# A change to a kernel

A Trainium2 kernel in raw Bass. Each change is traced through the code before it is run; then its result is given, and at the end why.

## The inputs

From the reference program:

~~~python
kernel_name = 'mk_seq_postln_d1_jaxref_r8_9eb48a'
~~~

The reference program's inputs, by name, type and shape:

~~~text
L0_attn_hidden_states: float32 [16, 256, 256]
L0_attn_qkv_w: float32 [6144, 256]
L0_attn_out_w: float32 [256, 2048]
L0_attn_gate_w: float32 [2048, 256]
L0_attn_norm_w: float32 [2048]
L0_ffn_gate_w: float32 [256, 64]
L0_ffn_bias: float32 [64]
L0_ffn_w_gate: float32 [64, 256, 96]
L0_ffn_w_up: float32 [64, 256, 96]
L0_ffn_w_down: float32 [64, 96, 256]
L0_ffn_ws_gate: float32 [256, 96]
L0_ffn_ws_up: float32 [256, 96]
L0_ffn_ws_down: float32 [96, 256]
~~~

## The kernel

This version passes the check below. Parts that the changes do not touch are left out, as marked.

~~~python
import concourse.bass as bass
from concourse import mybir
from contextlib import ExitStack
F32 = mybir.dt.float32
F16 = mybir.dt.float16
U32 = mybir.dt.uint32
ALU = mybir.AluOpType
ACT = mybir.ActivationFunctionType
P = 128
SEQS, T, HID = 16, 256, 256
TOK = SEQS * T
HEADS, HD = 32, 64
INNER = HEADS * HD
QH = 4
NQ = HEADS // QH
STEPS = SEQS * NQ
NT = T // P
NC = HID // P
QW, GW, OW = NC * 3 * 256, NC * 256, 2 * HID
PREP = QW + GW + OW
W_SCALE = 1024.0
EPS = 1e-5
EXP, TOPK, GROUPS, TOPG, FF = 64, 6, 8, 4, 96
CAP = 2 * ((2 * 128) * TOPK // EXP)
ROUTE_SCALE = 2.5
# ... lines 26 to 38 stand in the diff
def wait_apart(eng, passed, *waits):
    for sem, v in waits:
        wait(eng, sem, v)
    eng.sem_inc(passed, 1)
class Chain:
    def __init__(self, eng, sem, before, passed=None):
        self.eng, self.sem, self.before, self.n, self.passed = eng, sem, before, 0, passed
    def link(self, instruction):
        self.n += 1
        instruction.then_inc(self.sem, 1)
        if self.passed is None:
            self.eng.wait_ge(self.sem, self.before + self.n)
# ... lines 51 to 63 stand in the diff
        def sem(name):
            return ctx.enter_context(nc.semaphore(name))
        W = sb("W", [P, 2 * NQ * (QW + GW)], F16)
        Wv = W[:, :].rearrange("p (s q n) -> p s q n", s=2, q=NQ)
        Wo = sb("Wo", [P, 2, NQ, OW], F16)
        stage = sb("stage", [P, 2, PREP])
        D = sb("D", [P, NQ, QH * T])
        nw = sb("nw", [P, HEADS // 2])
        xs = sb("xs", [P, NC * T])
        xh = sb("xh", [P, 2 * NC * T], F16)
        xl = sb("xl", [P, 2 * NC * T], F16)
# ... lines 75 to 83 left out
        S = sb("S", [P, QH, T + P])
# ... lines 85 to 87 left out
        sq = sb("sq", [P, 2 * T])
        acc = sb("acc", [P, 2 * T])
        o32 = sb("o32", [P, NT, HID])
        z = sb("z", [P, NT, HID])
# ... lines 92 to 98 stand in the diff
        nmr = sb("nmr", [P, 2, FIN])
        frs = sb("frs", [P, 2, FIN])
        fmv = sb("fmv", [P, 2, FIN, 2])
        xr = sb("xr", [P, NT, ROW])
        x1T = sb("x1T", [P, NC, T])
        wr = sb("wr", [P, NC, EXP])
        wsh = sb("wsh", [P, NC, 2 * FF])
        wsd = sb("wsd", [FF, HID])
        b2 = sb("b2", [P, NT, EXP])
        ident = sb("ident", [P, P])
        triu = sb("triu", [P, T], F16)
        triu32 = sb("triu32", [P, T])
# ... lines 111 to 129 left out
        cumb = sb("cumb", [EXP, T + CAP])
        carry = sb("carry", [EXP, 1])
        vals = sb("vals", [EXP, CAP])
        found = sb("found", [EXP, CAP], U32)
# ... lines 134 to 153 stand in the diff
        W32 = W[:, :].bitcast(F32)
        ring = [W32[:, r * PAIR_W:(r + 1) * PAIR_W] for r in range(RING)]
# ... lines 156 to 163 stand in the diff
        pT, pH, pDn = [pQ, pG], [pK, pS0], [pV, pS1]
        s_dve_passed, s_pool_passed = sem("s_dve_passed"), sem("s_pool_passed")
# ... lines 166 to 176 stand in the diff
        s_xn = sem("s_xn")
        s_q, s_k, s_v, s_g = sem("s_q"), sem("s_k"), sem("s_v"), sem("s_g")
        s_qe, s_ke, s_ve, s_ge = sem("s_qe"), sem("s_ke"), sem("s_ve"), sem("s_ge")
        s_ql = sem("s_ql")
        s_q2 = sem("s_q2")
        s_k2 = sem("s_k2")
        s_S = sem("s_S")
# ... lines 184 to 206 left out
        s_zero = sem("s_zero")
        s_ids, s_idp, s_idx = sem("s_ids"), sem("s_idp"), sem("s_idx")
        s_slots = sem("s_slots")
        s_gcol = sem("s_gcol")
        s_ring = [sem(f"s_ring{i}") for i in range(RING)]
        s_gath = [sem(f"s_gath{i}") for i in range(4)]
# ... lines 213 to 221 stand in the diff
        def has(g):
            return not isinstance(g, int) or 0 <= g < STEPS
        def sequences(eng, step):
            for q in range(NQ):
# ... lines 226 to 231 left out
        def behind(b):
            return not (isinstance(b, int) and b == 0)
        @block.sync
# ... lines 235 to 260 stand in the diff
                    ahead = (b + 1) % SEQS
                    sp.dma_start(xs[:, :].rearrange("p (c n) -> p c n", c=NC),
                                 xT_t[bass.ds(ahead, 1)].rearrange("o p c n -> (o p) c n")).then_inc(s_xin, 16)
                sp.wait_ge(s_z, b)
                sp.dma_start(xn[:, :, :], x_t[bass.ds(b - 1, 1)].rearrange("o p t n -> (o p) t n")).then_inc(s_xn, 16)
                sp.wait_ge(s_bs, b + 1)
                sp.dma_start(base_t[bass.ds(b - 1, 1)].rearrange("o p t n -> (o p) t n"), bs[:, :, :]).then_inc(s_base, 16)
                sp.wait_ge(s_w, b)
                sp.dma_start(rows_t[bass.ds(b - 1, 1)].rearrange("o p t n -> (o p) t n"), xr[:, :, :]).then_inc(s_rows, 16)
            with sp.Fori(1, SEQS) as b:
                sequence(b)
            def load_pair(p, r):
                one = bass.ds(p, 1)
                sp.dma_start(ring[r][:, 0:4 * NC * FF], w_experts[one].rearrange("o p n -> (o p) n")).then_inc(s_ring[r], 16)
                sp.dma_start(ring[r][0:FF, 4 * NC * FF:PAIR_W], w_down[one].rearrange("o p n -> (o p) n")).then_inc(s_ring[r], 16)
            sp.wait_ge(s_g, STEPS)
            for r in range(RING):
                load_pair(r, r)
            sequence(SEQS)
            with sp.Fori(1, PAIRS // RING) as i:
# ... lines 281 to 300 stand in the diff
                for i, (a, m) in enumerate(terms):
                    last = nc.tensor.matmul(dst, a, m, start=(i == 0), stop=(i == len(terms) - 1), **kw)
                return last
            PASSES = [(0, 0), (1, 0), (0, 1)]
            def tokens(b, part, c, t0, n):
                at = (b % 2) * (NC * T) + (c * T + t0)
                return (xh, xl)[part][:, bass.ds(at, n)]
            def weights(part, q, col, n):
                return Wv[:, part, q, col:col + n]
            def transposed(b, q, bank, cols):
                for u in range(2):
                    last = group(bank[:, u * T:(u + 1) * T],
# ... lines 313 to 338 stand in the diff
                    pe.wait_ge(s_k2, h + 1)
                    wait(pe, s_Sm, 2 * h)
                else:
# ... lines 342 to 349 left out
            def attention(q, h):
                pe.wait_ge(s_Sm, 2 * h + 2)
                pe.wait_ge(s_ve, h + 1)
                wait(pe, s_sq, h)
# ... lines 354 to 363 left out
            def output(b, q, h):
                pe.wait_ge(s_yl, h + 1)
                if q == 0:
                    wait(pe, s_oe, b)
# ... lines 368 to 375 left out
            def piece(b, q, h):
                if q in (1, 2, 3, 4, 5, 6):
                    wait(pe, s_sq, h)
# ... lines 379 to 407 left out
                if q == 6:
# ... lines 409 to 411 left out
                    nc.tensor.matmul(pC[0:EXP, P:T], mask[:, 1, :], triu[:, 0:P], start=False, stop=True).then_inc(s_cum, 1)
            def bank_of_attention(b, q):
                if behind(b) and q == 6:
                    pe.wait_ge(s_bs, b + 1)
                elif behind(b) and q >= 2:
# ... lines 417 to 422 stand in the diff
                if has(g):
                    project_q(b, q, g)
                    project_k(b, q, g)
# ... lines 426 to 433 left out
                if has(g - 2):
                    output(b, (q - 2) % NQ, g - 2)
                if has(g - 1):
# ... lines 437 to 448 stand in the diff
                for c in range(NC):
                    last = nc.tensor.transpose(pT[r % 2][:, c * P:c * P + BANDS], xg[:, r, c * P:(c + 1) * P],
                                               ident[0:BANDS, 0:BANDS])
                last.then_inc(s_mT, 1)
            def gate_up(p, r):
                pe.wait_ge(s_xgT, p + 1)
                pe.wait_ge(s_ring[r], 32 * (p // 4 + 1) if isinstance(p, int) else p * 8 + (32 - 8 * r))
                wait(pe, s_mh, p - 1)
# ... lines 457 to 461 left out
            def down(p, r):
                pe.wait_ge(s_mh, p + 1)
                wait(pe, s_wo, p - 1)
# ... lines 465 to 480 left out
            pairs(PAIRS // RING - 1)
            down(PAIRS - 1, RING - 1)
        @block.scalar
# ... lines 484 to 491 stand in the diff
                                                ACT.Copy, scale=nw[:, 2 * Q + u:2 * Q + u + 1])
                last.then_inc(s_wh, 1)
            def act_q(q, g):
                act.wait_ge(s_q, g + 1)
                wait(act, s_q2, g)
                wait(act, s_S, 2 * (g - 1))
                nc.scalar.activation(q32[:, :, :], pQ[:, :].rearrange("p (u n) -> p u n", u=2), ACT.Silu, scale=1 / W_SCALE)
                for e, (a, z_) in enumerate(HALF):
                    src = pQ[a:z_, :].rearrange("p (u n) -> p u n", u=2)
# ... lines 501 to 503 left out
            def act_k(q, g):
                act.wait_ge(s_k, g + 1)
                wait(act, s_k2, g)
# ... lines 507 to 510 left out
                nc.scalar.activation(khB[64:128, :, :], b_, ACT.Silu, scale=1 / W_SCALE).then_inc(s_ke, 1)
            def act_v(q, g):
                act.wait_ge(s_v, g + 1)
                wait(act, s_C, g - 1)
                nc.scalar.activation(v32[q % 2][:, :, :].rearrange("p t n -> p (t n)"), pV[:, :], ACT.Silu,
                                     scale=1 / W_SCALE).then_inc(s_ve, 1)
            def act_gate(q, g):
                act.wait_ge(s_g, g + 1)
                wait(act, s_y, g - 1)
                nc.scalar.activation(gt[q % 2][:, :], pG[:, :], ACT.Tanh, scale=0.5 / W_SCALE).then_inc(s_ge, 1)
            def act_y(h):
                act.wait_ge(s_y, h + 1)
                wait(act, s_D, h)
                nc.scalar.activation(yh[:, :], y32[:, :], ACT.Copy).then_inc(s_yh, 1)
                wait(act, s_acc, h)
                nc.scalar.activation(sq[:, :], pC[:, :], ACT.Square).then_inc(s_sq, 1)
            def piece(b, q):
                if q == 3:
                    act.wait_ge(s_T, b)
                    nc.scalar.activation(x1T[:, :, :].rearrange("p c n -> p (c n)"), pC[:, :], ACT.Copy).then_inc(s_x1T, 1)
                if q == 4:
                    act.wait_ge(s_r, b)
                    nc.scalar.activation(th[:, :, :].rearrange("p t n -> p (t n)"), pC[:, 0:NT * EXP], ACT.Tanh,
                                         scale=0.5).then_inc(s_th, 1)
                if q == 5:
                    act.wait_ge(s_gu, b)
                    nc.scalar.activation(hs[:, :], pC[0:FF, 0:T], ACT.Silu).then_inc(s_hs, 1)
            def step(b, q):
# ... lines 539 to 555 stand in the diff
                act.wait_ge(s_mT, p + 1)
                wait(act, s_mgu, p - 1)
                nc.scalar.activation(xgT[:, r % 2, :, :],
                                     pT[r % 2][:, 0:NC * P].rearrange("p (c n) -> p c n", c=NC)[:, :, 0:BANDS],
                                     ACT.Copy).then_inc(s_xgT, 1)
            def pairs(i):
                for r in range(RING):
# ... lines 563 to 566 left out
                    wait(act, s_mh, p - 1)
                    nc.scalar.activation(mhs[:, r % 2, :], pH[r % 2][0:FF, 0:2 * CAP], ACT.Silu).then_inc(s_mhs, 1)
            evacuate(0, 0)
            pairs(0)
# ... lines 571 to 589 stand in the diff
                    last = nc.vector.scalar_tensor_tensor(Wo[:, 1, Q, cols], stage[:, i, a:a + HID],
                                                          nw[:, 2 * Q + u:2 * Q + u + 1], Wo[:, 0, Q, cols],
                                                          ALU.mult, ALU.subtract)
                last.then_inc(s_wl, 1)
            def gate(q, h):
                dve.wait_ge(s_C, h + 1)
                dve.wait_ge(s_ge, h + 1)
                nc.vector.scalar_tensor_tensor(y32[:, :], gt[q % 2][:, :], 1.0, pC[:, :], ALU.add, ALU.mult).then_inc(s_y, 1)
            def low_y(h):
                dve.wait_ge(s_yh, h + 1)
                nc.vector.tensor_tensor(yl[:, :], y32[:, :], yh[:, :], ALU.subtract).then_inc(s_yl, 1)
            def low_q(q, g):
# ... lines 602 to 604 left out
                nc.vector.tensor_tensor(l[64:128, :, 1, :], q32[64:128, :, :], h[64:128, :, 1, :], ALU.subtract).then_inc(s_ql, 1)
# ... lines 606 to 608 left out
            def low_k(q, g):
                dve.wait_ge(s_ke, g + 1)
                k = k2[q % 2]
                nc.vector.tensor_tensor(k[64:128, :, 0, :], k32[0:64, :, :], k[0:64, :, 0, :], ALU.subtract)
                nc.vector.tensor_tensor(k[64:128, :, 1, :], k32[64:128, :, :], khB[64:128, :, :], ALU.subtract).then_inc(s_k2, 1)
# ... lines 614 to 620 stand in the diff
                                        d[:, :, 0:P], ALU.mult).then_inc(s_Sm, 1)
            def norm_sums(b):
                f = (2 * W_SCALE) ** 2
                dve.wait_ge(s_ss, b)
                nc.vector.tensor_scalar(ssv[:, :], pC[:, 0:NT], f / INNER, f * EPS, ALU.mult, ALU.add).then_inc(s_sse, 1)
            def residual(b):
                chain = Chain(dve, s_ln1, LN1_LINKS * (b - 1), s_dve_passed)
                dve.wait_ge(s_oe, b)
                dve.wait_ge(s_rstd1, b)
                dve.wait_ge(s_xn, 16 * b)
                for t in range(NT):
                    last = nc.vector.scalar_tensor_tensor(z[:, t, :], o32[:, t, :], rstd1[:, t:t + 1], xn[:, t, :], ALU.mult, ALU.add)
# ... lines 633 to 642 stand in the diff
                nc.vector.tensor_copy(ssv[:, :], vv[:, 0:NT]).then_inc(s_var, 1)
                assert chain.n == LN1_LINKS
            def normed(b):
# ... lines 646 to 652 left out
            def route_scores(b):
                chain = route["chain"] = Chain(dve, s_route, ROUTE_LINKS * (b - 1), s_dve_passed)
# ... lines 655 to 661 left out
            def route_groups(b):
                chain = route["chain"]
# ... lines 664 to 673 left out
            def route_experts(b):
                chain = route["chain"]
# ... lines 676 to 686 left out
            def route_weights(b):
                chain = route["chain"]
# ... lines 689 to 699 left out
            def evacuate_output(b):
                dve.wait_ge(s_D, 8 * b)
                nc.vector.tensor_copy(o32[:, :, :].rearrange("p t n -> p (t n)"), pO[:, :]).then_inc(s_oe, 1)
            def add_shared(b):
                dve.wait_ge(s_dn, b)
                dve.wait_ge(s_base, 16 * b)
                nc.vector.tensor_tensor(bs[:, :, :], pC[:, :].rearrange("p (t n) -> p t n", t=NT), xr[:, :, 0:HID],
                                        ALU.add).then_inc(s_bs, 1)
            def running_counts(b):
                dve.wait_ge(s_cum, b)
                nc.vector.tensor_scalar(cumb[:, 0:T], pC[0:EXP, 0:T], carry[:, 0:1], None, ALU.add).then_inc(s_cume, 1)
# ... lines 711 to 714 left out
            def fill_slots(b):
                chain = Chain(dve, s_find, FIND_LINKS * (b - 1), s_dve_passed)
                chain.link(nc.vector.tensor_copy(carry[:, :], cumb[:, T - 1:T]))
# ... lines 718 to 728 stand in the diff
                        evacuate_output(b)
                        residual(b)
                    if q == 4:
                        route_scores(b)
                    if q == 5:
                        dve.wait_ge(s_hs, b)
                        nc.vector.tensor_tensor(hT[:, :], hs[:, :], pC[0:FF, T:2 * T], ALU.mult).then_inc(s_h, 1)
# ... lines 736 to 752 left out
                if has(g - 1):
                    decayed(b, (q - 1) % NQ, g - 1, 0)
                if has(g):
# ... lines 756 to 761 stand in the diff
            nc.vector.memset(zeros[:, :], 0.0).then_inc(s_init, 1)
# ... lines 763 to 796 stand in the diff
                for r in range(RING):
                    p = RING * i + r
                    dve.wait_ge(s_mhs, p + 1)
# ... lines 800 to 806 stand in the diff
                        gather_column(p + 3, (r + 3) % 4)
            for p in range(3):
                gather_column(p, p)
            pairs(0)
            with dve.Fori(1, PAIRS // RING - 1) as i:
# ... lines 812 to 837 stand in the diff
                at = (b % 2) * (NC * T)
                waits = [(s_xin, 16 * (b + 1))]
                if not (isinstance(b, int) and b < 2):
                    waits.append((s_g, NQ * (b - 1)))
                wait_apart(pool, s_pool_passed, *waits)
                nc.gpsimd.tensor_copy(xh[:, bass.ds(at, NC * T)], xs[:, :]).then_inc(s_xh, 1)
                pool.wait_ge(s_xh, b + 1)
                nc.gpsimd.tensor_tensor(xl[:, bass.ds(at, NC * T)], xs[:, :], xh[:, bass.ds(at, NC * T)], ALU.subtract).then_inc(s_x, 1)
            def add_squares(b, q, h):
                if q == 0:
                    wait_apart(pool, s_pool_passed, (s_sq, h + 1), (s_ss, b))
                    nc.gpsimd.tensor_copy(acc[:, :], sq[:, :]).then_inc(s_acc, 1)
                else:
                    pool.wait_ge(s_sq, h + 1)
                    pool.wait_ge(s_acc, h)
                    nc.gpsimd.tensor_tensor(acc[:, :], acc[:, :], sq[:, :], ALU.add).then_inc(s_acc, 1)
            def step(b, q):
                g = b * NQ + q
                last_b = isinstance(b, int) and b == SEQS
                if behind(b) and q == 2:
# ... lines 858 to 860 left out
                    nc.gpsimd.tensor_tensor(rstd2[:, 0:NT], vv[:, 0:NT], mhalf[:, 0:NT], ALU.pow).then_inc(s_rstd2, 1)
                if has(g - 2):
                    add_squares(b, (q - 2) % NQ, g - 2)
                if q == 3 and not last_b:
# ... lines 865 to 872 stand in the diff
                nc.gpsimd.indirect_dma_start(xg[:, r, :], None, grows[:, :],
                                             bass.IndirectOffsetOnAxis(ap=gcol[:, r:r + 1], axis=0)).then_inc(s_gath[r], 16)
            def pairs(i):
                for r in range(RING):
# ... lines 877 to 886 stand in the diff
            pool.wait_ge(s_base, 16 * (SEQS + 1))
            pool.wait_ge(s_zero, 16)
            pairs(0)
# ... lines 890 to 896 stand in the diff
    import numpy as np
    import concourse.bacc as bacc
# ... lines 899 to 905 stand in the diff
    slope = (slope * np.float32(1.0 - 0 / (32 - 1 + 1e-05) + 1e-05)).astype(np.float32)
    dist = np.arange(T)[None, :] - np.arange(P)[:, None]
    decay = np.where(dist >= 0, np.exp(-slope.astype(np.float64)[:, None, None] * np.maximum(dist, 0)), 0.0).astype(np.float32)
# ... lines 909 to 916 stand in the diff
        "x": x,
        "xT": x.T,
        "wprep": np.concatenate([qkv, gate, wout], axis=2),
# ... lines 920 to 923 left out
        "w_router": by_chunk(a["L0_ffn_gate_w"]),
        "bias2": np.broadcast_to(a["L0_ffn_bias"][None, None, :], (P, NT, EXP)),
        "w_shared": by_chunk(np.concatenate([a["L0_ffn_ws_gate"], a["L0_ffn_ws_up"]], axis=1)),
# ... lines 927 to 933 stand in the diff
    aps = {k: nc.dram_tensor(k, v.shape, mybir.dt.from_np(v.dtype), kind="ExternalInput").ap() for k, v in arrays.items()}
    out = nc.dram_tensor("out", (TOK, HID), F32, kind="ExternalOutput").ap()
    block_kernel(nc, **aps, out=out)
    r = run_bass_kernel_spmd(nc, [arrays], core_ids=[0])
    return r.results[0]["out"].reshape(SEQS, T, HID)
~~~

## The check

Each version is built for the chip and then run in the instruction-level simulator with its race detector on. The run must end, and the outputs must be finite and agree with the reference within bounds. A version can fail by a data race, a semaphore race, a deadlock, NaN or inf, wrong values, a read of memory that it has not written, or a refusal by the build. The simulator fills memory that was never written with NaN and refuses most reads of bytes that still belong to an earlier tile.

## Change 1, to the kernel above

~~~diff
--- before.py
+++ after.py
@@ -26,13 +26,23 @@
 PAIRS = EXP // 2
 ROW = HID + EXP
 BANDS = 112
-DUMMY = 64
+BAND = 64
 NEG = -1e30
 FAR = 8192.0
 RING = 4
 PAIR_W = 2 * 2 * NC * FF + 2 * HID
 FIN = 4
-LN1_LINKS, ROUTE_LINKS, FIND_LINKS, FIN_LINKS = 3, 14, 5, 3
+FINALS = TOK // P // FIN
+LN1_LINKS, ROUTE_LINKS, FIND_LINKS = 3, 14, 5
+PARTS = 4
+PART = NC * 256
+EARLY = 2
+def parts_split(quad, part):
+    steps = PARTS + 1 if quad < EARLY else 2
+    before = quad * (PARTS + 1) if quad < EARLY else EARLY * (PARTS + 1) + (quad - EARLY) * 2
+    return before + (part + 1 if quad < EARLY else (1 if part < PARTS else steps))
+def split_ranges(quad):
+    return [(i * PART, (i + 1) * PART) for i in range(PARTS)] if quad < EARLY else [(0, PARTS * PART)]
 def wait(eng, sem, value):
     if not (isinstance(value, int) and value <= 0):
         eng.wait_ge(sem, value)
@@ -51,13 +61,13 @@
         else:
             wait_apart(self.eng, self.passed, (self.sem, self.before + self.n))
 def block_kernel(nc, x, xT, wprep, normw, decay, eye, tri, w_router, bias2, w_shared, w_shared_down,
-                 w_experts, w_down, pair_pick, out):
+                 w_experts, w_down, slot_consts, out):
     grows = nc.dram_tensor("gather_rows", (TOK, ROW), F32, kind="Internal").ap()
-    sums = [nc.dram_tensor(f"sums{i}", (TOK + DUMMY, HID), F32, kind="Internal").ap() for i in range(2)]
+    sums = nc.dram_tensor("sums", (2 * TOK + P, HID), F32, kind="Internal").ap()
     x_t = x.rearrange("(b t p) n -> b p t n", t=NT, p=P)
     xT_t = xT.rearrange("(c p) (b n) -> b p c n", p=P, b=SEQS)
     rows_t = grows.rearrange("(b t p) n -> b p t n", t=NT, p=P)
-    base_t = sums[0][0:TOK, :].rearrange("(b t p) n -> b p t n", t=NT, p=P)
+    base_t = sums[0:TOK, :].rearrange("(b t p) n -> b p t n", t=NT, p=P)
     with ExitStack() as ctx:
         def sb(name, shape, dt=F32):
             return ctx.enter_context(nc.sbuf_tensor(f"sb_{name}", shape, dt))
@@ -92,7 +102,7 @@
         ssv = sb("ssv", [P, NT])
         rstd1 = sb("rstd1", [P, NT])
         mhalf = sb("mhalf", [P, FIN])
-        st6 = sb("st6", [P, FIN, 6])
+        st6 = sb("st6", [P, 2, FIN, 6])
         mv = sb("mv", [P, FIN, 2])
         vv = sb("vv", [P, FIN])
         rstd2 = sb("rstd2", [P, FIN])
@@ -134,20 +144,23 @@
         foundf = sb("foundf", [EXP, CAP])
         pen = sb("pen", [EXP, CAP])
         cand = sb("cand", [EXP, CAP])
-        ids = sb("ids", [EXP, CAP])
-        idsg = sb("idsg", [EXP, CAP])
+        ids = sb("ids", [EXP, BAND])
+        idsg = sb("idsg", [EXP, BAND])
+        idss = sb("idss", [EXP, BAND])
         first = sb("first", [EXP, 1])
-        dummy = sb("dummy", [EXP, CAP])
-        pick = sb("pick", [EXP, 2 + PAIRS])
+        slotc = sb("slotc", [EXP, 3 + PAIRS + BAND])
+        pick, pairof, region, dummy = (slotc[:, 0:2], slotc[:, 2:2 + PAIRS], slotc[:, 2 + PAIRS:3 + PAIRS],
+                                       slotc[:, 3 + PAIRS:3 + PAIRS + BAND])
+        bandg = sb("bandg", [EXP, BANDS])
         bands = sb("bands", [EXP, BANDS])
         gidx = sb("gidx", [BANDS, PAIRS], U32)
-        sidx = sb("sidx", [CAP, EXP], U32)
+        sidx = sb("sidx", [BANDS, PAIRS], U32)
         gcol = sb("gcol", [BANDS, 4], U32)
-        scol = sb("scol", [CAP, 4, 2], U32)
-        zeros = sb("zeros", [P, 512])
+        scol = sb("scol", [BANDS, 4], U32)
+        zeros = sb("zeros", [P, HID])
         flat = stage[:, :, :].rearrange("p s n -> p (s n)")
         xg = flat[0:BANDS, 0:4 * ROW].rearrange("p (s n) -> p s n", s=4)
-        wo = flat[0:CAP, 1280:2304].rearrange("p (s e n) -> p s e n", s=2, e=2)
+        wo = flat[0:BANDS, 1280:1792].rearrange("p (s n) -> p s n", s=2)
         xgT = flat[:, 2304:2752].rearrange("p (s c n) -> p s c n", s=2, c=NC)
         mhs = flat[0:FF, 2752:2944].rearrange("p (s n) -> p s n", s=2)
         mh = flat[0:FF, 2944:3136].rearrange("p (s n) -> p s n", s=2)
@@ -156,8 +169,10 @@
         ring_gu = [s[:, 0:4 * NC * FF].rearrange("p (e g c f) -> p e g c f", e=2, g=2, c=NC) for s in ring]
         ring_d = [s[0:FF, 4 * NC * FF:PAIR_W].rearrange("p (e n) -> p e n", e=2) for s in ring]
         D1 = D[:, :, :].rearrange("p q n -> p (q n)")
-        f0 = [D1[:, r * 1024:(r + 1) * 1024].rearrange("p (k n) -> p k n", k=FIN) for r in range(4)]
-        f1 = [D1[:, (4 + r) * 1024:(5 + r) * 1024].rearrange("p (k n) -> p k n", k=FIN) for r in range(4)]
+        CHUNK = FIN * HID
+        f0 = [D1[:, c * CHUNK:(c + 1) * CHUNK].rearrange("p (k n) -> p k n", k=FIN) for c in range(FINALS)]
+        behind_ring = W32[:, RING * PAIR_W:RING * PAIR_W + FINALS * CHUNK]
+        f1 = [behind_ring[:, c * CHUNK:(c + 1) * CHUNK].rearrange("p (k n) -> p k n", k=FIN) for c in range(FINALS)]
         pQ, pK, pV, pG, pS0, pS1, pC, pO = [
             ctx.enter_context(nc.psum_tensor(n, [P, 512], F32))
             for n in ("pQ", "pK", "pV", "pG", "pS0", "pS1", "pC", "pO")]
@@ -166,11 +181,12 @@
         s_const = sem("s_const")
         s_init = sem("s_init")
         s_tri = sem("s_tri")
-        s_nw = sem("s_nw")
+        s_nwin, s_nw = sem("s_nwin"), sem("s_nw")
         s_mhalf = sem("s_mhalf")
+        s_part = [sem(f"s_part{i}") for i in range(PARTS)]
         s_stage = [sem(f"s_stage{i}") for i in range(2)]
-        s_wh = sem("s_wh")
-        s_wl = sem("s_wl")
+        s_decay = [sem(f"s_decay{i}") for i in range(2)]
+        s_wh, s_wl = sem("s_wh"), sem("s_wl")
         s_xin = sem("s_xin")
         s_xh = sem("s_xh")
         s_x = sem("s_x")
@@ -213,9 +229,9 @@
         s_mT, s_xgT = sem("s_mT"), sem("s_xgT")
         s_mgu, s_mhs, s_mh = sem("s_mgu"), sem("s_mhs"), sem("s_mh")
         s_md, s_wo = sem("s_md"), sem("s_wo")
-        s_sc = [sem(f"s_sc{i}") for i in range(2)]
-        s_fl = [sem(f"s_fl{i}") for i in range(4)]
-        s_fin = sem("s_fin")
+        s_sc = sem("s_sc")
+        s_fl = [sem(f"s_fl{i}") for i in range(FINALS)]
+        s_fadd, s_fst, s_fag = sem("s_fadd"), sem("s_fst"), sem("s_fag")
         s_fv, s_frs, s_nm, s_fo, s_out = sem("s_fv"), sem("s_frs"), sem("s_nm"), sem("s_fo"), sem("s_out")
         block = ctx.enter_context(nc.Block())
         HALF = [(0, 64), (64, 128)]
@@ -235,26 +251,32 @@
         def _(sp):
             def load_weights(Q):
                 if Q >= 2:
-                    sp.wait_ge(s_wl, Q - 1)
+                    sp.wait_ge(s_wl, parts_split(Q - 2, PARTS))
                 sp.dma_start(stage[:, Q % 2, :], wprep[Q]).then_inc(s_stage[Q % 2], 16)
-                sp.dma_start(D[:, Q, :], decay[Q]).then_inc(s_stage[Q % 2], 16)
+            def load_decays(Q):
+                sp.dma_start(D[:, Q, :], decay[Q]).then_inc(s_decay[Q % 2], 16)
             sp.dma_start(xs[:, :].rearrange("p (c n) -> p c n", c=NC), xT_t[0]).then_inc(s_xin, 16)
-            sp.dma_start(nw[:, :], normw).then_inc(s_const, 16)
-            load_weights(0)
+            for i in range(PARTS):
+                sp.dma_start(stage[:, 0, i * PART:(i + 1) * PART], wprep[0][:, i * PART:(i + 1) * PART]).then_inc(s_part[i], 16)
+            sp.dma_start(nw[:, :], normw).then_inc(s_nwin, 16)
+            sp.dma_start(stage[:, 0, PARTS * PART:PREP], wprep[0][:, PARTS * PART:PREP]).then_inc(s_stage[0], 16)
             load_weights(1)
+            load_decays(0)
+            load_decays(1)
             small = [(ident[:, :], eye), (triu32[:, :], tri), (wr[:, :, :], w_router), (b2[:, :, :], bias2),
-                     (wsh[:, :, :], w_shared), (wsd[:, :], w_shared_down), (pick[:, :], pair_pick)]
+                     (wsh[:, :, :], w_shared), (wsd[:, :], w_shared_down), (slotc[:, :], slot_consts)]
             for dst, src in small:
                 sp.dma_start(dst, src).then_inc(s_const, 16)
             sp.wait_ge(s_x, 1)
             sp.dma_start(xs[:, :].rearrange("p (c n) -> p c n", c=NC), xT_t[1]).then_inc(s_xin, 16)
             for Q in range(2, NQ):
                 load_weights(Q)
+                load_decays(Q)
             sp.wait_ge(s_init, 1)
-            sp.dma_start(sums[1][0:TOK, :].rearrange("(p k) n -> p (k n)", p=P).rearrange("p (r m) -> p r m", m=512),
-                         zeros[:, :].unsqueeze(1).broadcast_to([P, TOK * HID // P // 512, 512])).then_inc(s_zero, 16)
+            sp.dma_start(sums[TOK:2 * TOK, :].rearrange("(p k) n -> p (k n)", p=P).rearrange("p (r m) -> p r m", m=HID),
+                         zeros[:, :].unsqueeze(1).broadcast_to([P, TOK // P, HID])).then_inc(s_zero, 16)
             for i, opened in enumerate((s_rows, s_base)):
-                sp.dma_start(sums[i][TOK:TOK + DUMMY, :], zeros[0:DUMMY, 0:HID]).then_inc(opened, 16)
+                sp.dma_start(sums[2 * TOK + BAND * i:2 * TOK + BAND * (i + 1), :], zeros[0:BAND, 0:HID]).then_inc(opened, 16)
             def sequence(b):
                 if not (isinstance(b, int) and b == SEQS):
                     sp.wait_ge(s_x, b + 1)
@@ -281,20 +303,15 @@
                 for r in range(RING):
                     sp.wait_ge(s_md, RING * (i - 1) + r + 1)
                     load_pair(RING * i + r, r)
-            parts = [a[0:TOK, :].rearrange("(p c k) n -> c p k n", p=P, k=FIN) for a in (*sums, out)]
-            for i in range(2):
-                sp.wait_ge(s_sc[i], 16 * PAIRS)
-            chunks = TOK // P // FIN
-            for c in range(chunks + 3):
-                if c < chunks:
-                    if c >= 4:
-                        sp.wait_ge(s_out, 16 * (c - 3))
-                    sp.dma_start(f0[c % 4], parts[0][c]).then_inc(s_fl[c % 4], 16)
-                    sp.dma_start(f1[c % 4], parts[1][c]).then_inc(s_fl[c % 4], 16)
-                if c >= 3:
-                    sp.wait_ge(s_fo, c - 2)
-                    sp.dma_start(parts[2][c - 3], f1[(c - 3) % 4]).then_inc(s_out, 16)
-            sp.wait_ge(s_out, 16 * chunks)
+            parts = [a.rearrange("(p c k) n -> c p k n", p=P, k=FIN) for a in (sums[0:TOK, :], sums[TOK:2 * TOK, :], out)]
+            sp.wait_ge(s_sc, 16 * PAIRS)
+            for c in range(FINALS):
+                sp.dma_start(f0[c], parts[0][c]).then_inc(s_fl[c], 16)
+                sp.dma_start(f1[c], parts[1][c]).then_inc(s_fl[c], 16)
+            for c in range(FINALS):
+                sp.wait_ge(s_fo, c + 1)
+                sp.dma_start(parts[2][c], f1[c]).then_inc(s_out, 16)
+            sp.wait_ge(s_out, 16 * FINALS)
         @block.tensor
         def _(pe):
             def group(dst, terms, **kw):
@@ -313,26 +330,31 @@
                                  [(weights(w, q, cols(c) + u * P, P), tokens(b, t, c, 0, T))
                                   for c in range(NC) for w, t in PASSES])
                 return last
+            def weights_split(b, q, part):
+                if isinstance(b, int) and b == 0:
+                    pe.wait_ge(s_wl, parts_split(q, part))
             def project_q(b, q, g):
-                if isinstance(b, int):
-                    pe.wait_ge(s_wl, q + 1)
+                weights_split(b, q, 0)
                 if q == 0:
                     pe.wait_ge(s_x, b + 1)
                 wait(pe, s_qe, g)
-                transposed(b, q, pQ, lambda c: c * 768).then_inc(s_q, 1)
+                transposed(b, q, pQ, lambda c: c * 256).then_inc(s_q, 1)
             def project_k(b, q, g):
+                weights_split(b, q, 1)
                 wait(pe, s_ke, g)
-                transposed(b, q, pK, lambda c: c * 768 + 256).then_inc(s_k, 1)
+                transposed(b, q, pK, lambda c: PART + c * 256).then_inc(s_k, 1)
             def project_v(b, q, g):
+                weights_split(b, q, 2)
                 wait(pe, s_ve, g)
                 for t in range(NT):
                     last = group(pV[:, t * T:(t + 1) * T],
-                                 [(tokens(b, tk, c, t * P, P), weights(w, q, c * 768 + 512, QH * HD))
+                                 [(tokens(b, tk, c, t * P, P), weights(w, q, 2 * PART + c * 256, QH * HD))
                                   for c in range(NC) for w, tk in PASSES])
                 last.then_inc(s_v, 1)
             def project_gate(b, q, g):
+                weights_split(b, q, 3)
                 wait(pe, s_ge, g)
-                transposed(b, q, pG, lambda c: QW + c * 256).then_inc(s_g, 1)
+                transposed(b, q, pG, lambda c: 3 * PART + c * 256).then_inc(s_g, 1)
             def scores(q, h, u):
                 if u == 0:
                     pe.wait_ge(s_q2, h + 1)
@@ -417,6 +439,9 @@
                     pe.wait_ge({2: s_sse, 3: s_x1T, 4: s_th, 5: s_h, 7: s_cume}[q], b)
             def step(b, q):
                 g = b * NQ + q
+                if isinstance(b, int) and b == 0 and q == 2:
+                    pe.wait_ge(s_const, 16 * 7)
+                    pe.wait_ge(s_tri, 1)
                 if isinstance(b, int) and b == SEQS and q >= 2:
                     piece(b, q, STEPS)
                     return
@@ -437,12 +462,11 @@
                     scores((q - 1) % NQ, g - 1, 1)
                 if behind(b):
                     piece(b, q, g - 1)
-            pe.wait_ge(s_const, 16 * 8)
-            pe.wait_ge(s_tri, 1)
             sequences(pe, step)
             pe.wait_ge(s_ids, 1)
-            nc.tensor.matmul(pC[0:BANDS, 0:PAIRS], bands[:, :], pick[:, 2:2 + PAIRS], start=True, stop=True)
-            nc.tensor.matmul(pO[0:CAP, 0:EXP], ids[:, :], ident[0:EXP, 0:EXP], start=True, stop=True).then_inc(s_idp, 1)
+            for dst, a in ((pC, bandg), (pO, bands)):
+                last = nc.tensor.matmul(dst[0:BANDS, 0:PAIRS], a[:, :], pairof, start=True, stop=True)
+            last.then_inc(s_idp, 1)
             def transpose_rows(p, r):
                 pe.wait_ge(s_gath[r], 16 * (p // 4 + 1) if isinstance(p, int) else p * 4 + (16 - 4 * r))
                 wait(pe, s_xgT, p - 1)
@@ -484,8 +508,15 @@
         def _(act):
             def split_weights(Q):
                 i = Q % 2
-                act.wait_ge(s_stage[i], 32 * (Q // 2 + 1))
-                nc.scalar.activation(Wv[:, 0, Q, :], stage[:, i, 0:QW + GW], ACT.Copy, scale=W_SCALE)
+                if Q > 0:
+                    act.wait_ge(s_stage[i], 16 * (Q // 2 + 1))
+                for n, (a, z_) in enumerate(split_ranges(Q)):
+                    if Q == 0:
+                        act.wait_ge(s_part[n], 16)
+                    nc.scalar.activation(Wv[:, 0, Q, a:z_], stage[:, i, a:z_], ACT.Copy, scale=W_SCALE).then_inc(s_wh, 1)
+                if Q == 0:
+                    act.wait_ge(s_stage[i], 16)
+                    act.wait_ge(s_nw, 1)
                 for u in range(2):
                     a = QW + GW + u * HID
                     last = nc.scalar.activation(Wo[:, 0, Q, u * HID:(u + 1) * HID], stage[:, i, a:a + HID],
@@ -539,17 +570,21 @@
                 g = b * NQ + q
                 if behind(b):
                     piece(b, q)
-                if isinstance(b, int) and b == 0 and q + 1 < NQ:
+                first = isinstance(b, int) and b == 0
+                if first and 0 < q < NQ - 1:
                     split_weights(q + 1)
                 if has(g):
                     act_q(q, g)
+                if first and q == 0:
+                    split_weights(1)
                 if has(g - 2):
                     act_y(g - 2)
                 if has(g):
                     act_k(q, g)
                     act_v(q, g)
                     act_gate(q, g)
-            act.wait_ge(s_nw, 1)
+            act.wait_ge(s_xin, 16)
+            nc.scalar.activation(xh[:, 0:NC * T], xs[:, :], ACT.Copy).then_inc(s_xh, 1)
             split_weights(0)
             sequences(act, step)
             def evacuate(p, r):
@@ -571,19 +606,21 @@
             with act.Fori(1, PAIRS // RING - 1) as i:
                 pairs(i)
             pairs(PAIRS // RING - 1)
-            for c in range(TOK // P // FIN):
+            for c in range(FINALS):
                 act.wait_ge(s_nm, c + 1)
                 for k in range(FIN):
-                    last = nc.scalar.activation(f1[c % 4][:, k, :], f0[c % 4][:, k, :], ACT.Identity,
+                    last = nc.scalar.activation(f1[c][:, k, :], f0[c][:, k, :], ACT.Identity,
                                                 scale=frs[:, c % 2, k:k + 1], bias=nmr[:, c % 2, k:k + 1])
                 last.then_inc(s_fo, 1)
         @block.vector
         def _(dve):
             def split_weights(Q):
                 i = Q % 2
-                dve.wait_ge(s_wh, Q + 1)
-                nc.vector.scalar_tensor_tensor(Wv[:, 1, Q, :], stage[:, i, 0:QW + GW], W_SCALE, Wv[:, 0, Q, :],
-                                               ALU.mult, ALU.subtract)
+                for n, (a, z_) in enumerate(split_ranges(Q)):
+                    dve.wait_ge(s_wh, parts_split(Q, n))
+                    nc.vector.scalar_tensor_tensor(Wv[:, 1, Q, a:z_], stage[:, i, a:z_], W_SCALE, Wv[:, 0, Q, a:z_],
+                                                   ALU.mult, ALU.subtract).then_inc(s_wl, 1)
+                dve.wait_ge(s_wh, parts_split(Q, PARTS))
                 for u in range(2):
                     a = QW + GW + u * HID
                     cols = slice(u * HID, (u + 1) * HID)
@@ -614,7 +651,7 @@
             def decayed(b, q, h, u):
                 dve.wait_ge(s_S, 2 * h + u + 1)
                 if isinstance(b, int) and u == 0 and b == 0:
-                    dve.wait_ge(s_stage[q % 2], 32 * (q // 2 + 1))
+                    dve.wait_ge(s_decay[q % 2], 16 * (q // 2 + 1))
                 d = D[:, q, :].rearrange("p (h n) -> p h n", h=QH)[:, 2 * u:2 * u + 2, :]
                 nc.vector.tensor_tensor(S[:, 2 * u:2 * u + 2, 0:T], pS0[:, :].rearrange("p (h n) -> p h n", h=2), d, ALU.mult)
                 nc.vector.tensor_tensor(S[:, 2 * u:2 * u + 2, T:T + P], pS1[:, 0:2 * P].rearrange("p (h n) -> p h n", h=2),
@@ -633,10 +670,10 @@
                 last.then_inc(s_z, 1)
                 dve.wait_ge(s_z, b + 1)
                 for t in range(NT):
-                    last = nc.vector.bn_stats(st6[:, t, :], z[:, t, :])
+                    last = nc.vector.bn_stats(st6[:, 0, t, :], z[:, t, :])
                 chain.link(last)
                 for t in range(NT):
-                    last = nc.vector.bn_aggr(mv[:, t, :], st6[:, t, :])
+                    last = nc.vector.bn_aggr(mv[:, t, :], st6[:, 0, t, :])
                 chain.link(last)
                 last = nc.vector.tensor_scalar(vv[:, 0:NT], mv[:, 0:NT, 1], EPS, None, ALU.add)
                 chain.link(last)
@@ -718,11 +755,16 @@
                 chain.link(nc.vector.tensor_copy(foundf[:, :], found[:, :]))
                 chain.link(nc.vector.tensor_scalar(pen[:, :], foundf[:, :], float(T), FAR, ALU.is_ge, ALU.mult))
                 chain.link(nc.vector.scalar_tensor_tensor(cand[:, :], foundf[:, :], first[:, 0:1], pen[:, :], ALU.add, ALU.add))
-                nc.vector.tensor_tensor(ids[:, :], ids[:, :], cand[:, :], ALU.min)
+                nc.vector.tensor_tensor(ids[:, 0:CAP], ids[:, 0:CAP], cand[:, :], ALU.min)
                 chain.link(nc.vector.tensor_scalar(first[:, :], first[:, :], float(T), None, ALU.add))
                 assert chain.n == FIND_LINKS, chain.n
             def step(b, q):
                 g = b * NQ + q
+                if isinstance(b, int) and b == 0 and q == 1:
+                    dve.wait_ge(s_const, 16 * 7)
+                    nc.vector.tensor_copy(triu[:, :], triu32[:, :]).then_inc(s_tri, 1)
+                    dve.wait_ge(s_mhalf, 2)
+                    nc.vector.tensor_copy(cumb[:, T:T + CAP], vals[:, :])
                 if behind(b):
                     if q == 2:
                         norm_sums(b)
@@ -756,6 +798,10 @@
                     low_k(q, g)
                 if has(g - 1):
                     decayed(b, (q - 1) % NQ, g - 1, 1)
+                if isinstance(b, int) and b == 0 and q == NQ - 1:
+                    dve.wait_ge(s_decay[q % 2], 16 * (q // 2 + 1))
+                if isinstance(b, int) and b == SEQS and q == 1:
+                    nc.vector.memset(flat[0:BANDS, 1280:1792], 0.0)
                 if behind(b) and q == 7:
                     fill_slots(b)
                     route_weights(b)
@@ -763,34 +809,33 @@
             nc.vector.memset(z[:, :, :], 0.0).then_inc(s_z, 1)
             nc.vector.memset(bs[:, :, :], 0.0).then_inc(s_bs, 1)
             for a, value in ((ones[:, :], 1.0), (gs[:, :, :], NEG), (carry[:, :], 0.0), (first[:, :], 0.0),
-                             (bands[:, :], 0.0), (ids[:, :], 4 * FAR)):
+                             (ids[:, :], 4 * FAR)):
                 nc.vector.memset(a, value)
-            dve.wait_ge(s_const, 16 * 8)
+            dve.wait_ge(s_xh, 1)
+            nc.vector.tensor_tensor(xl[:, 0:NC * T], xs[:, :], xh[:, 0:NC * T], ALU.subtract).then_inc(s_x, 1)
+            dve.wait_ge(s_nwin, 16)
             nc.vector.tensor_scalar(nw[:, :], nw[:, :], W_SCALE, None, ALU.mult).then_inc(s_nw, 1)
-            nc.vector.tensor_copy(triu[:, :], triu32[:, :]).then_inc(s_tri, 1)
-            dve.wait_ge(s_mhalf, 3)
-            nc.vector.tensor_copy(cumb[:, T:T + CAP], vals[:, :])
             split_weights(0)
             sequences(dve, step)
             chain = Chain(dve, s_slots, 0)
-            chain.link(nc.vector.tensor_tensor(ids[:, :], ids[:, :], dummy[:, :], ALU.min))
+            nc.vector.scalar_tensor_tensor(idss[:, :], ids[:, :], region, dummy, ALU.add, ALU.min)
             chain.link(nc.vector.tensor_scalar(idsg[:, :], ids[:, :], float(TOK - 1), None, ALU.min))
-            for e in range(2):
-                last = nc.vector.tensor_scalar(bands[:, 64 * e:64 * e + CAP], idsg[:, :], pick[:, e:e + 1], None, ALU.mult)
+            for dst, src in ((bandg, idsg), (bands, idss)):
+                for e, (a, z_) in enumerate(((0, BAND), (BAND, BANDS))):
+                    last = nc.vector.tensor_scalar(dst[:, a:z_], src[:, 0:z_ - a], pick[:, e:e + 1], None, ALU.mult)
             last.then_inc(s_ids, 1)
             dve.wait_ge(s_idp, 1)
             nc.vector.tensor_copy(gidx[:, :], pC[0:BANDS, 0:PAIRS])
-            nc.vector.tensor_copy(sidx[:, :], pO[0:CAP, 0:EXP]).then_inc(s_idx, 1)
+            nc.vector.tensor_copy(sidx[:, :], pO[0:BANDS, 0:PAIRS]).then_inc(s_idx, 1)
             dve.wait_ge(s_idx, 1)
             def gather_column(p, r):
                 nc.vector.tensor_copy(gcol[:, r:r + 1], gidx[:, bass.ds(p, 1)]).then_inc(s_gcol, 1)
             def weigh(p, r):
                 dve.wait_ge(s_md, p + 1)
+                wait(dve, s_sc, 16 * (p - 1))
                 for e in range(2):
-                    wait(dve, s_sc[e], 16 * (p - 1))
-                for e in range(2):
-                    a = 64 * e
-                    last = nc.vector.tensor_scalar(wo[:, r % 2, e, :], pDn[r % 2][a:a + CAP, 0:HID],
+                    a = BAND * e
+                    last = nc.vector.tensor_scalar(wo[a:a + CAP, r % 2, :], pDn[r % 2][a:a + CAP, 0:HID],
                                                    xg[a:a + CAP, r, bass.ds(2 * p + (HID + e), 1)], None, ALU.mult)
                 last.then_inc(s_wo, 1)
             def pairs(i):
@@ -800,7 +845,7 @@
                     wait(dve, s_md, p - 1)
                     nc.vector.tensor_tensor(mh[:, r % 2, :], mhs[:, r % 2, :], pH[r % 2][0:FF, 2 * CAP:4 * CAP],
                                             ALU.mult).then_inc(s_mh, 1)
-                    nc.vector.tensor_copy(scol[:, r, :], sidx[:, bass.ds(2 * p, 2)])
+                    nc.vector.tensor_copy(scol[:, r:r + 1], sidx[:, bass.ds(p, 1)])
                     if not (isinstance(p, int) and p == 0):
                         weigh(p - 1, (r - 1) % RING)
                     if not (isinstance(p, int) and p + 3 >= PAIRS):
@@ -812,26 +857,31 @@
                 pairs(i)
             pairs(PAIRS // RING - 1)
             weigh(PAIRS - 1, RING - 1)
-            chunks = TOK // P // FIN
-            chain = Chain(dve, s_fin, 0)
-            for c in range(chunks + 1):
-                if c < chunks:
-                    dve.wait_ge(s_fl[c % 4], 32 * (c // 4 + 1))
+            for c in range(FINALS + 2):
+                if c < FINALS:
+                    dve.wait_ge(s_fl[c], 32)
+                    nc.vector.tensor_tensor(f0[c], f0[c], f1[c], ALU.add).then_inc(s_fadd, 1)
+                if 1 <= c <= FINALS:
+                    dve.wait_ge(s_fst, c)
+                    if c >= 3:
+                        dve.wait_ge(s_fo, c - 2)
+                    for k in range(FIN):
+                        last = nc.vector.bn_aggr(fmv[:, (c - 1) % 2, k, :], st6[:, (c - 1) % 2, k, :])
+                    last.then_inc(s_fag, 1)
+                if c < FINALS:
+                    dve.wait_ge(s_fadd, c + 1)
+                    for k in range(FIN):
+                        last = nc.vector.bn_stats(st6[:, c % 2, k, :], f0[c][:, k, :])
+                    last.then_inc(s_fst, 1)
+                if 1 <= c <= FINALS:
+                    dve.wait_ge(s_fag, c)
                     if c >= 2:
-                        dve.wait_ge(s_fo, c - 1)
-                    chain.link(nc.vector.tensor_tensor(f0[c % 4], f0[c % 4], f1[c % 4], ALU.add))
-                    for k in range(FIN):
-                        last = nc.vector.bn_stats(st6[:, k, :], f0[c % 4][:, k, :])
-                    chain.link(last)
-                    for k in range(FIN):
-                        last = nc.vector.bn_aggr(fmv[:, c % 2, k, :], st6[:, k, :])
-                    chain.link(last)
-                if c >= 1:
-                    dve.wait_ge(s_frs, c)
-                    nc.vector.scalar_tensor_tensor(nmr[:, (c - 1) % 2, :], fmv[:, (c - 1) % 2, :, 0], -1.0, frs[:, (c - 1) % 2, :],
+                        dve.wait_ge(s_frs, c - 1)
+                    nc.vector.tensor_scalar(vv[:, :], fmv[:, (c - 1) % 2, :, 1], EPS, None, ALU.add).then_inc(s_fv, 1)
+                if c >= 2:
+                    dve.wait_ge(s_frs, c - 1)
+                    nc.vector.scalar_tensor_tensor(nmr[:, c % 2, :], fmv[:, c % 2, :, 0], -1.0, frs[:, c % 2, :],
                                                    ALU.mult, ALU.mult).then_inc(s_nm, 1)
-                if c < chunks:
-                    nc.vector.tensor_scalar(vv[:, :], fmv[:, c % 2, :, 1], EPS, None, ALU.add).then_inc(s_fv, 1)
         @block.gpsimd
         def _(pool):
             def split_tokens(b):
@@ -865,8 +915,6 @@
                     split_tokens(b + 1)
             nc.gpsimd.memset(mhalf[:, :], -0.5).then_inc(s_mhalf, 1)
             nc.gpsimd.iota(vals[:, :], [[1, CAP]], base=1, channel_multiplier=0, allow_small_or_imprecise_dtypes=True).then_inc(s_mhalf, 1)
-            nc.gpsimd.iota(dummy[:, :], [[1, CAP]], base=TOK, channel_multiplier=0, allow_small_or_imprecise_dtypes=True).then_inc(s_mhalf, 1)
-            split_tokens(0)
             sequences(pool, step)
             def gather(p, r):
                 wait_apart(pool, s_pool_passed, (s_gcol, p + 1), (s_wo, p - 3))
@@ -877,10 +925,9 @@
                     p = RING * i + r
                     if not (isinstance(p, int) and p + 3 >= PAIRS):
                         gather(p + 3, (r + 3) % 4)
-                    for e in range(2):
-                        wait_apart(pool, s_pool_passed, (s_wo, p + 1), (s_sc[e], 16 * p))
-                        nc.gpsimd.indirect_dma_start(sums[e][:, :], bass.IndirectOffsetOnAxis(ap=scol[:, r, e:e + 1], axis=0),
-                                                     wo[:, r % 2, e, :], None, compute_op=ALU.add).then_inc(s_sc[e], 16)
+                    wait_apart(pool, s_pool_passed, (s_wo, p + 1), (s_sc, 16 * p))
+                    nc.gpsimd.indirect_dma_start(sums[:, :], bass.IndirectOffsetOnAxis(ap=scol[:, r:r + 1], axis=0),
+                                                 wo[:, r % 2, :], None, compute_op=ALU.add).then_inc(s_sc, 16)
             pool.wait_ge(s_rows, 16 * (SEQS + 1))
             for p in range(3):
                 gather(p, p)
@@ -890,7 +937,7 @@
             with pool.Fori(1, PAIRS // RING - 1) as i:
                 pairs(i)
             pairs(PAIRS // RING - 1)
-            for c in range(TOK // P // FIN):
+            for c in range(FINALS):
                 pool.wait_ge(s_fv, c + 1)
                 nc.gpsimd.tensor_tensor(frs[:, c % 2, :], vv[:, :], mhalf[:, :], ALU.pow).then_inc(s_frs, 1)
 def kernel(**inputs):
@@ -899,7 +946,7 @@
     from concourse.bass_utils import run_bass_kernel_spmd
     a = {k: np.asarray(v) for k, v in inputs.items()}
     x = np.ascontiguousarray(a["L0_attn_hidden_states"]).reshape(TOK, HID)
-    qkv = a["L0_attn_qkv_w"].reshape(NQ, QH, 3, HD, NC, P).transpose(0, 5, 4, 2, 1, 3).reshape(NQ, P, QW)
+    qkv = a["L0_attn_qkv_w"].reshape(NQ, QH, 3, HD, NC, P).transpose(0, 5, 2, 4, 1, 3).reshape(NQ, P, QW)
     gate = a["L0_attn_gate_w"].reshape(NQ, QH * HD, NC, P).transpose(0, 3, 2, 1).reshape(NQ, P, GW)
     wout = a["L0_attn_out_w"].reshape(HID, NQ, 2, P).transpose(1, 3, 2, 0).reshape(NQ, P, OW)
     slope = ((1.0 / 2.0 ** (8.0 / HEADS)) ** (np.arange(HEADS, dtype=np.float32) + np.float32(1.0))).astype(np.float32)
@@ -909,8 +956,9 @@
     decay = decay.reshape(NQ, QH, P, T).transpose(0, 2, 1, 3).reshape(NQ, P, QH * T)
     tri = np.concatenate([np.triu(np.ones((P, P), np.float32)), np.ones((P, T - P), np.float32)], axis=1)
     e = np.arange(EXP)
-    pair_pick = np.concatenate([(e[:, None] % 2 == np.arange(2)[None, :]),
-                                (e[:, None] // 2 == np.arange(PAIRS)[None, :])], axis=1).astype(np.float32)
+    slot_consts = np.concatenate([e[:, None] % 2 == np.arange(2)[None, :], e[:, None] // 2 == np.arange(PAIRS)[None, :],
+                                  TOK * (e[:, None] % 2), 2 * TOK + BAND * (e[:, None] % 2) + np.arange(BAND)[None, :]],
+                                 axis=1).astype(np.float32)
     by_chunk = lambda w: w.reshape(NC, P, -1).transpose(1, 0, 2)
     gu = np.stack([a["L0_ffn_w_gate"], a["L0_ffn_w_up"]], axis=1).reshape(PAIRS, 2, 2, NC, P, FF)
     arrays = {
@@ -927,7 +975,7 @@
         "w_shared_down": a["L0_ffn_ws_down"],
         "w_experts": gu.transpose(0, 4, 1, 2, 3, 5).reshape(PAIRS, P, 4 * NC * FF),
         "w_down": a["L0_ffn_w_down"].reshape(PAIRS, 2, FF, HID).transpose(0, 2, 1, 3).reshape(PAIRS, FF, 2 * HID),
-        "pair_pick": pair_pick,
+        "slot_consts": slot_consts,
     }
     arrays = {k: np.ascontiguousarray(v) for k, v in arrays.items()}
     nc = bacc.Bacc("TRN2", target_bir_lowering=False, num_devices=1)
~~~

### Trace

1. The diff in order.
 - Constants: `BAND = 64`, `FINALS` = 8, `PARTS` = 4, `PART` = 512, `parts_split`, `split_ranges`.
 - DRAM: `sums` becomes one tensor of 8320 rows.
 - SBUF: `st6` doubled, `ids`/`idss`/`bandg`/`slotc`/`scol`/`zeros`/`wo` reshaped, `f0` over D, `f1` behind the ring in W.
 - Semaphores: `s_nwin`, `s_part[4]`, `s_decay[2]`, a single `s_sc`, `s_fl[8]`, `s_fadd`, `s_fst`, `s_fag`.
 - SP: weight parts, separate `load_decays`, zero fills, final loads.
 - PE: waits per weight part, columns reordered, late constant wait, two index matmuls.
 - ACT: prologue writes `xh`; splits move.
 - DVE: splits by part, `xl` prologue, decay waits, `wo` memset, slot arithmetic, `weigh`, final pipeline.
 - Pool: no `split_tokens(0)`, one scatter per pair. Host: weight transpose and `slot_consts`.

2. Weight parts. `parts_split(0,0..4)` gives 1..5 and quad 1 gives 6..10. Quad 2 gives 11 for parts 0..3 and 12 for part 4; quad 7 ends at 22. ACT and DVE each increment four times plus once for Q = 0 and 1, and once plus once afterwards. Counts agree. The host order (3, NC, QH, HD) puts q, k and v at 0, 512 and 1024, and the gate at 1536. PE columns match.

3. Does the stage reload stay ordered? `load_weights(2)` waits `s_wl` ≥ 5, and DVE reached 5 only after ACT waited `s_stage[0]` ≥ 16. The tail of Q = 0 is therefore complete before Q = 2 is issued on `s_stage[0]`. Q = 3 waits for 10, which covers Q = 1. These waits each have one possible set of increments.

4. Prologue tokens. ACT waits `s_xin` ≥ 16 and writes `xh`; DVE waits `s_xh` ≥ 1 and writes `xl`, raising `s_x`. SP then refills `xs`. Pool's `split_tokens(1)` waits `s_xin` ≥ 32, which lies behind `s_x` ≥ 1, so the second increments of `s_xh` and `s_x` follow the first. `nw` arrives under `s_nwin`, is scaled, and ACT waits `s_nw`. No circular wait appears: the constants are issued before SP waits on `s_x`.

5. Does the decay stream keep the order it had? Before, `D` for quad Q shared `s_stage[Q % 2]` with its weights, and ACT waited 32, so `s_wl` also proved the decay load complete. Now:
 - SP issues `load_decays(0)` with 16 on `s_decay[0]`, then `load_decays(1)` on `s_decay[1]`.
 - Later, in `for Q in range(2, NQ)`, `load_weights(2)` waits `s_wl` ≥ 5 and `load_decays(2)` puts another 16 on `s_decay[0]`.
 - The preceding waits are `s_x` ≥ 1 and `s_wl` ≥ 5.
 `s_x` rests on `xs`. The value `s_wl` = 5 rests on `s_part[0..3]`, `s_stage[0]`, `s_nwin` and the split itself. None rests on `s_decay[0]`.

6. Could DVE's own decay wait come before that issue and close the gap? `decayed` for quad 0 runs in step q = 1, with `dve.wait_ge(s_decay[0], 16)`. `split_weights(0)` stands before `sequences(dve, step)`, so `s_wl` reaches 5 before DVE reaches this wait. SP can issue decay 2 while decay 0 is in flight. The wait for 16 can then be filled by a mixture, for example 12 engine completions from decay 0 and 4 from decay 2.

7. Does one SP queue order them? The Trainium skill's DMA page states that completion is not FIFO per issuing engine, and that two in-flight DMAs sharing one semaphore let a wait pass before the earlier data has landed. So queue order does not close this. The consequence is that `tensor_tensor(S..., d, ALU.mult)` may read `D[:, 0, :]` before it has landed. The odd pair is similar: decay 3 follows `s_wl` ≥ 10, which has no wait on decay 1. Later quads depend partly on where the unprinted DVE split calls stand; quad 0 does not need them.

8. The added wait on `s_decay[1]` ≥ 64 at b = 0, q = 7 is for the full total of four loads. It protects quad 7 used in sequence 1 and is exact. It comes too late for quad 0.

9. Slots. `CAP` is 48. Token ids are at most 4095; odd experts add 4096, giving at most 8191. Unfilled slots are at least 8448, so `min` picks `dummy`, between 8192 and 8319. Columns 48..63 start at 32768 and also become dummy rows. Indices within one scatter are unique. The gather index is clipped to 4095. The matmul of [64,112] with [64,32] gives [112,32], within one bank for each of `pC` and `pO`.

10. Are `wo` rows 48..63 written? `memset(flat[0:BANDS, 1280:1792], 0.0)` runs at b = 16, q = 1, after every weight split. `weigh` fills rows 0..47 and 64..111. Scatter p waits `s_wo` ≥ p + 1 and `s_sc` ≥ 16p, so only one accumulation is in flight. `weigh(p)` waits 16(p − 1), which covers scatter p − 2 in the same slot. A rewrite of `scol` at p follows the earlier wait for 16(p − 3), covering scatter p − 4.

11. Final pipeline. D holds 8192 floats, exactly eight chunks of 1024. W32 has 16384, and `f1` ends at 5120 + 8192 = 13312. At c = 3 DVE waits `s_fo` ≥ 1, whose `s_nm` came at c = 2. A middle trip, c = 5, waits `s_fo` ≥ 3, supplied through nm at c = 4. At c = 9 it waits `s_frs` ≥ 8, supplied from `s_fv` at c = 8. The `frs`, `nmr`, `fmv` and `st6` slots each lie behind a wait for their previous reader. Each `s_fl[c]` wait is the whole total, 32.

12. Late constants. Seven loads give 112; DVE waits before the q = 1 triangle copy and PE before q = 2. `vals` follows `s_mhalf` ≥ 2. Zero fills of rows 4096..8191 and 8192..8319 are waited by Pool before the scatters.

13. Weighing. Space, indices, final chunks and startup order close. The decay semaphore stays open: two SP loads on `s_decay[0]` have no completion order between them, and DVE waits for the first value only. The missing order exists on every schedule, though stale data would appear only on some. The forecast is a semaphore race at this wait; some doubt remains over whether the detector treats loads from one queue as ordered.

Verdict before the run: it fails with a semaphore race (chance of passing: 27 in 100).

### Result

The version passed the check.

## Why change 1 passed

A near version failed with a data race:

~~~text
RaceCondition: Single-core race (core 0)
READ(sb_D) without proper synchronization with prior op WRITE(sb_D) that updates s_decay1 to 64, but this READ only waited on s_decay1 >= 48. The prior op is SDMA packets on HWDGE queue of SP (qSPDynamicHW) engines 0,1,2,3,4,5,6,7,8,9,10,11,12,13,14,15 (#29 on engine 0).
Prior Instruction I-88 :  SP DMACopy out=[dt.float32@sb_D_set+7168:[[8192, 128], [1, 1024]]] in=[dt.float32@decay_set+917504:[[1024, 128], [1, 1024]]] queue=qSPDynamicHW mode=Copy oob_is_err=True cce_op=AluOpType.bypass single_packet=False ant_dge_precooked=True  update:S[s_decay1]+=16
[cut]
~~~

From that version to this one:

~~~diff
--- before.py
+++ after.py
@@ -799,4 +799,6 @@
                 if has(g - 1):
                     decayed(b, (q - 1) % NQ, g - 1, 1)
+                if isinstance(b, int) and b == 0 and q == NQ - 1:
+                    dve.wait_ge(s_decay[q % 2], 16 * (q // 2 + 1))
                 if isinstance(b, int) and b == SEQS and q == 1:
                     nc.vector.memset(flat[0:BANDS, 1280:1792], 0.0)
~~~

The riskiest change gives the decay loads their own semaphores, with up to two in flight on each. Quad 7 is the weak place. `decayed` waits on `s_decay` only when `b == 0`, but quad 7 is read at the next sequence's q = 0. The added `dve.wait_ge(s_decay[q % 2], 16 * (q // 2 + 1))` at q = 7 waits for 64, the total of decays 1, 3, 5 and 7. Without it, the last wait is quad 5's 48. The message says exactly this: offset 7168 is quad 7, and the read waited only for 48.

The partial counts are backed by later loads on the same SP queue. Decays 0 and 1 precede the constants, and DVE passes `dve.wait_ge(s_const, 16 * 7)` before reading quad 0. For Q = 1 to 6, decay Q precedes weights Q + 1. ACT's `split_weights(q + 1)` waits for those weights before `act_q`, which the scores need.

The deciding rule is the Trainium skill's DMA page: a semaphore increment lands only after every earlier write from its SDMA engine. Such full counts, posted by loads that use all 16 engines, therefore cover the earlier 16-engine decay loads. This chip argument comes from the page and the code; it was not run on a chip.

The trace in hindsight. Steps 7 and 13 went wrong, and so did the mixture in step 6; the facts in step 5 hold. Step 7 said "queue order does not close this", and step 13 said "The missing order exists on every schedule". The mixture on `s_decay[0]` is a fair worry about that semaphore alone, but no other wait before the read was searched. Step 12 even noted that DVE waits for 112 on `s_const` before the q = 1 triangle copy. That stands ahead of `decayed` for quad 0. The `small` loads are issued after `load_decays(0)` and `load_decays(1)`, and `ident` fills 128 partitions, so its increments come from all 16 engines behind the decay writes.

For the odd pair, step 7 stopped at `s_wl` ≥ 10. The ACT order, `split_weights(q + 1)` before `act_q`, protects quad 1 through weights 2. Step 8 computed the 64 correctly but judged it against quad 0. It did not say that quad 7 has neither a later weight load nor a wait inside `decayed`.

To carry over. When DMA loads are moved to a shared semaphore of their own, check for each read every wait ahead of it, including full counts of later 16-engine loads on the same queue. Check the last load separately, since a wait for a later load may be missing ahead of its read.
